# A change to a kernel

A Trainium2 kernel in raw Bass. Each change is traced through the code before it is run; then its result is given, and at the end why.

## The inputs

From the reference program:

~~~python
kernel_name = 'mk_early_fusion_d1_tok_img256_r4_36b31c'
~~~

The reference program's inputs, by name, type and shape:

~~~text
x: float32 [64, 64, 64, 64]
txt: float32 [64, 128, 64]
L0_tok_ln_q_w: float32 [64]
L0_tok_ln_q_b: float32 [64]
L0_tok_Wq: float32 [64, 64]
L0_tok_ln_kv_w: float32 [64]
L0_tok_ln_kv_b: float32 [64]
L0_tok_Wkv: float32 [128, 64]
L0_tok_proj_w: float32 [64, 64]
L0_tok_proj_b: float32 [64]
L0_attn_gamma: float32 [64]
L0_attn_beta: float32 [64]
L0_attn_Wq: float32 [64, 256]
L0_attn_Wk: float32 [64, 256]
L0_attn_Wv: float32 [64, 256]
L0_attn_Wg: float32 [64, 256]
L0_attn_bg: float32 [256]
L0_attn_Wo: float32 [256, 64]
L0_attn_bo: float32 [64]
L0_ffn_route_id: int32 [64]
L0_ffn_Wi: float32 [128, 64]
L0_ffn_bi: float32 [128]
L0_ffn_Wr: float32 [2, 16, 128, 128]
L0_ffn_br: float32 [2, 16, 128]
L0_ffn_Ws: float32 [2, 1, 128, 128]
L0_ffn_bs: float32 [2, 1, 128]
L0_ffn_Wo: float32 [64, 128]
L0_ffn_bo: float32 [64]
~~~

## The kernel

This version passes the check below. Parts that the changes do not touch are left out, as marked.

~~~python
from contextlib import ExitStack
import numpy as np
import concourse.bass as bass
from concourse import mybir
ALU = mybir.AluOpType
ACT = mybir.ActivationFunctionType
AX = mybir.AxisListType.X
F32 = mybir.dt.float32
F16 = mybir.dt.float16
I32 = mybir.dt.int32
NEWTON = 3
ROOT_FACTOR = 0.375
PAIRS, RING = 32, 4
P = 128
# ... lines 15 to 19 left out
def spread(ap, axis, count):
    ap = ap.unsqueeze(axis)
    shape = list(ap.shape)
    shape[axis] = count
    return ap.to_broadcast(shape)
# ... lines 25 to 31 left out
class Memory:
    def __init__(self, nc, stack, prefix=""):
        self.nc, self.stack, self.prefix = nc, stack, prefix
    def sb(self, name, shape, dtype=F32):
        return self.stack.enter_context(self.nc.sbuf_tensor(self.prefix + name, shape, dtype))
    def ps(self, name, shape, dtype=F32):
        return self.stack.enter_context(self.nc.psum_tensor(self.prefix + name, shape, dtype))
    def sem(self, name):
        return self.stack.enter_context(self.nc.semaphore(self.prefix + name))
# ... lines 41 to 43 left out
class SetupWeights:
    LOADS, SPLITS, OTHERS = 11, 8, 5
    FIRST, ALL = 13, 21
    def __init__(self, x, w, k, t, scratch, banks):
        C = 64
        self.x, self.w, self.k, self.bank = x, w, k, banks
# ... lines 50 to 66 left out
        self.vec, self.product, self.weights_moved = t.sem("vec"), t.sem("product"), t.sem("weights_moved")
# ... lines 68 to 94 left out
    def constants(self, pool):
# ... lines 96 to 103 left out
        pool.tensor_copy(self.k.ident16[:], self.k.ident[:]).then_inc(self.made, 1)
    def stepper(self, dve):
        def step(instruction):
            self.steps += 1
            instruction.then_inc(self.vec, 1)
            dve.wait_ge(self.vec, self.steps)
# ... lines 110 to 128 left out
    def prepare_split(self, dve):
# ... lines 130 to 132 left out
        split = [(self.k.w_qk[:, 0].rearrange("p (g a h c) -> p a g h c", g=4, a=2, h=2)[:, n],
# ... lines 134 to 142 left out
    def halves(self, dve, n, dst, src_of, scale=1.0):
        dve.wait_ge(self.product, n + 1)
        dve.tensor_scalar(dst[0:64, 0:64], src_of(0), scale, None, ALU.mult)
        dve.tensor_scalar(dst[64:128, 64:128], src_of(1), scale, None, ALU.mult).then_inc(self.weights_moved, 1)
# ... lines 147 to 154 left out
    def move_part(self, dve, n):
        step = self.stepper(dve)
        def copy(dst, src, scale=1.0):
            dve.wait_ge(self.product, n + 1)
            dve.tensor_scalar(dst, src, scale, None, ALU.mult).then_inc(self.weights_moved, 1)
        bank = self.bank[n % 2]
# ... lines 161 to 183 left out
    def turn_first(self, pe):
        pe.wait_ge(self.made, 2)
        pe.wait_ge(self.vec, self.FIRST)
        pe.transpose(self.next_bank(pe)[:, 0:128], self.wkv2[:].rearrange("p a b -> p (a b)"), self.k.ident[:]).then_inc(self.product, 1)
        pe.transpose(self.next_bank(pe)[:, 0:64], self.wq2[:].rearrange("p a b -> p (a b)"),
                     self.k.ident[0:64, 0:64]).then_inc(self.product, 1)
    def turn_part(self, pe, n):
        bank = self.next_bank(pe)
# ... lines 192 to 202 left out
        else:
            pe.wait_ge(self.vec, self.ALL)
            last = pe.transpose(bank[:, 0:32], self.brs[:], self.k.ident[0:32, 0:32])
        last.then_inc(self.product, 1)
def local_attention(nc, x, w, text_store, zT, k):
    ROOTING = 10
    with ExitStack() as stack:
# ... lines 210 to 224 left out
        top = t.sb("top", [P, 16])
        weight = t.sb("weight", [P, 256])
        inv = [t.sb(f"inv{i}", [P, 16]) for i in range(2)]
# ... lines 228 to 235 left out
        logit, var, half_sq, denom = l_bank[:, 0:256], l_bank[:, 256:324], l_bank[:, 324:392], l_bank[:, 392:408]
# ... lines 237 to 249 left out
        top_ready, shifted, exp_ready = t.sem("top_ready"), t.sem("shifted"), t.sem("exp_ready")
        weight_ready, denom_ready, inv_ready = t.sem("weight_ready"), t.sem("denom_ready"), t.sem("inv_ready")
        v_mm, wv_done, agg_part, agg_ready = t.sem("v_mm"), t.sem("wv_done"), t.sem("agg_part"), t.sem("agg_ready")
# ... lines 253 to 289 left out
        with nc.Block() as block:
# ... lines 291 to 320 left out
            def _(pool):
# ... lines 322 to 343 left out
                def normalise(u, half):
# ... lines 345 to 347 left out
                    pool.tensor_tensor(agg_n[:].rearrange("p (g d) -> p g d", d=8),
                                       agg[:].rearrange("p (g d) -> p g d", d=8),
                                       spread(inv[half][:], 2, 8), ALU.mult).then_inc(agg_n_ready, 1)
                def weigh_text(r):
# ... lines 352 to 354 left out
                    pool.tensor_tensor(part, part, spread(k.gamma_row[:], 1, 2), ALU.mult).then_inc(text_weighted, 1)
                    pool.wait_ge(text_weighted, r + 1)
                    pool.tensor_tensor(part, part, spread(k.beta_row[:], 1, 2), ALU.add).then_inc(text_done, 1)
                def second_text_part(m):
                    pool.wait_ge(text_hi, m + 1)
                    pool.tensor_tensor(text_split[m][:, :, 1, :], k.h_tok[:, 16 * m:16 * m + 16, 2, :], text_split[m][:, :, 0, :],
                                       ALU.subtract).then_inc(text_split_ready, 1)
# ... lines 362 to 380 left out
            def _(act):
                load_half(act, x, k, 0, 0, 0)
                load_half(act, x, k, 0, 0, 1)
                def reorder(r, slot, half, i):
                    s2 = slot % 2
                    act.wait_ge(x_loaded[s2][half], 16 * (r // 2) + 16)
                    if i == 0:
                        wait(act, v_mm, 8 * (r - RING) + 4 * half + 4)
# ... lines 389 to 393 left out
                def square_pixels(r, slot, half, img, part):
# ... lines 395 to 397 left out
                    bank = square_banks(r, half, part)[img]
# ... lines 399 to 410 left out
                def affine_means(r):
# ... lines 412 to 414 left out
                    act.activation(q_hatT[:], q_bank[:, 0:256], ACT.Identity, bias=k.lnq_b[:, 0:1],
                                   scale=k.lnq_w[:, 0:1]).then_inc(q_hatT_ready, 1)
                def move_queries(r, slot):
                    wait(act, kq_done, 8 * (r - 2) + 8)
                    act.wait_ge(q_mm, r + 1)
                    act.activation(q[slot % 2][:].rearrange("p a b -> p (a b)"), q_bank[:, 256:512], ACT.Copy).then_inc(q_ready, 1)
                def exponential(u):
                    act.wait_ge(shifted, u + 1)
                    act.activation(logit, logit, ACT.Exp).then_inc(exp_ready, 1)
                def turned(u):
                    act.wait_ge(agg_turned, u + 1)
                    wait(act, proj_mm, u)
                    act.activation(aggT[:], token_bank(u)[:, 0:P], ACT.Copy).then_inc(aggT_ready, 1)
                def first_text_part(m):
                    act.wait_ge(text_done, 8 * m + 8)
                    act.wait_ge(feat_done, 2 * PAIRS)
                    act.wait_ge(v_mm, 4 * (2 * PAIRS - 4))
                    act.activation(text_split[m][:, :, 0, :], k.h_tok[:, 16 * m:16 * m + 16, 2, :], ACT.Copy).then_inc(text_hi, 1)
                def move_text(m, a):
                    act.wait_ge(text_turned, 2 * m + a + 1)
                    act.wait_ge(v_mm, 4 * (2 * PAIRS - 6))
                    act.wait_ge(feat_done, 2 * PAIRS)
                    act.activation(zT[:, 16 * m + 8 * a:16 * m + 8 * a + 8, 2 * P:3 * P], text_bank, ACT.Copy).then_inc(text_moved, 1)
                def normalise_text(b):
                    act.wait_ge(text_ready, 1)
                    act.activation(k.h_tok[:, b, 2, :], k.h_tok[:, b, 2, :], ACT.Identity, bias=text_shift[:, b:b + 1],
                                   scale=text_rstd[:, b:b + 1]).then_inc(text_normed, 1)
# ... lines 442 to 510 left out
            def _(pe):
# ... lines 512 to 533 left out
                def prepare_b(r):
                    pe.wait_ge(q_hat_ready, r + 1)
                    for half in range(2):
                        last = pe.transpose(q_bank[:, P * half:P * half + P], q_hat[:, P * half:P * half + P], k.ident[:])
# ... lines 538 to 550 left out
                def values(u, slot, half, i):
                    if u < LATE or 4 * (u - LATE) + i < 3:
                        wait(pe, wv_done, min(4 * u + i, 4 * LATE))
                        if u >= LATE and i > 0:
                            pe.wait_ge(summed_squares[i - 1], 4 * PAIRS)
                    else:
                        pe.wait_ge(wv_done, 4 * u + i - 2)
                    bank = value_bank(u, i)
                    for j in range(4):
                        last = pe.matmul(bank[:, j, :], patches(slot, half, i, j), k.w_v[:],
                                         start=True, stop=True)
                    last.then_inc(v_mm, 1)
# ... lines 563 to 569 left out
                def turn(u):
# ... lines 571 to 573 left out
                    pe.transpose(token_bank(u)[:, 0:P], agg_n[:], k.ident[:]).then_inc(agg_turned, 1)
                def project(u, slot, half):
                    pe.wait_ge(aggT_ready, u + 1)
                    bank = token_bank(u)
                    pe.matmul(bank[:, P:2 * P], aggT[:], k.w_proj[:], start=True, stop=False)
                    pe.matmul(bank[:, P:2 * P], feat_ch[slot][:, half, :], k.mean_ident[:], start=False, stop=True).then_inc(proj_mm, 1)
                def sum_last(half, i):
                    pe.wait_ge(wv_done, 4 * LAST + i + 1)
                    pe.wait_ge(kq_done, 4 * LAST + 4)
                    for n in range(4 * i, 4 * i + 4):
                        last = pe.matmul(last_sum, k.ident[:], wv[half][:, n], start=(n == 0), stop=(n == 15))
                    if i == 3:
                        last.then_inc(last_summed, 1)
                def body(r, slot, halves=(0, 1)):
                    for half in halves:
# ... lines 589 to 596 left out
                        if unit_in(u - 1):
                            values(u - 1, prev, other, 0)
# ... lines 599 to 602 left out
                        if unit_in(u - 1):
                            values(u - 1, prev, other, 1)
                        if unit_in(u):
                            keys(u, slot, half, 3)
                        if unit_in(u - 1):
                            values(u - 1, prev, other, 2)
# ... lines 609 to 618 left out
                        if unit_in(u - 1):
                            values(u - 1, prev, other, 3)
# ... lines 621 to 628 left out
                def empty(slot):
                    values(LAST, at(slot, -1), 1, 0)
                    turn_text(2, 0)
                    values(LAST, at(slot, -1), 1, 1)
                    values(LAST, at(slot, -1), 1, 2)
                    turn_text(2, 1)
                    values(LAST, at(slot, -1), 1, 3)
# ... lines 636 to 645 left out
                pe.wait_ge(setup.vec, 3)
# ... lines 647 to 674 left out
            def _(dve):
# ... lines 676 to 706 left out
                def normalise_means(r, slot):
                    view = "p (g c) -> p g c"
                    dve.wait_ge(rstd_ready, r + 1)
                    dve.scalar_tensor_tensor(out=q_hat[:].rearrange(view, g=4), in0=q_bank[:, 256:512].rearrange(view, g=4),
                                             scalar=ROOT_FACTOR / 16, in1=spread(rstd[slot % 2][:, 32:34].rearrange("p g m -> p (g m)"), 2, 64),
                                             op0=ALU.mult, op1=ALU.mult).then_inc(q_hat_ready, 1)
                def score(u, r, slot, half, i):
                    dve.wait_ge(k_mm, 4 * u + i + 1)
                    dve.wait_ge(q_ready, r + 1)
                    dve.tensor_tensor(kq[:, 4 * i:4 * i + 4, :], k_bank[i % 2][:],
                                      spread(q[slot % 2][:, half, :], 1, 4), ALU.mult).then_inc(kq_done, 1)
                def sum_scores(u, part):
# ... lines 719 to 721 left out
                    dve.tensor_reduce(logit[:, P * part:P * part + P],
                                      kq[:, 8 * part:8 * part + 8].rearrange("p n (h d) -> p (n h) d", d=8), AX, ALU.add).then_inc(logits_raw, 1)
                def scale_logits(u, slot, half):
                    dve.wait_ge(logits_raw, 2 * u + 2)
                    rs = rstd[slot % 2][:, 16 * half:16 * half + 16].rearrange("p g m -> p (g m)")
                    dve.tensor_tensor(logit.rearrange("p (a h) -> p a h", h=8), logit.rearrange("p (a h) -> p a h", h=8),
                                      spread(rs, 2, 8), ALU.mult).then_inc(logits_ready, 1)
                def find_top(u):
                    dve.wait_ge(logits_ready, u + 1)
                    dve.tensor_reduce(top[:], logit.rearrange("p (n g) -> p g n", g=16), AX, ALU.max).then_inc(top_ready, 1)
                def shift(u):
                    dve.wait_ge(top_ready, u + 1)
                    dve.tensor_tensor(logit.rearrange("p (n g) -> p n g", g=16), logit.rearrange("p (n g) -> p n g", g=16),
                                      spread(top[:], 1, 16), ALU.subtract).then_inc(shifted, 1)
                def weights(u, slot, half):
                    dve.wait_ge(exp_ready, u + 1)
                    wait(dve, wv_done, 4 * u)
                    rs = rstd[slot % 2][:, 16 * half:16 * half + 16].rearrange("p g m -> p (g m)")
                    dve.tensor_tensor(weight[:].rearrange("p (a h) -> p a h", h=8), logit.rearrange("p (a h) -> p a h", h=8),
                                      spread(rs, 2, 8), ALU.mult).then_inc(weight_ready, 1)
                def denominators(u):
                    dve.wait_ge(exp_ready, u + 1)
                    dve.tensor_reduce(denom, logit.rearrange("p (n g) -> p g n", g=16), AX, ALU.add).then_inc(denom_ready, 1)
                def invert(u, half):
                    dve.wait_ge(denom_ready, u + 1)
                    wait(dve, agg_n_ready, u - 1)
                    dve.reciprocal(inv[half][:], denom).then_inc(inv_ready, 1)
                def weigh(u, half, i):
                    dve.wait_ge(v_mm, 4 * u + i + 1)
                    dve.wait_ge(weight_ready, u + 1)
                    wait(dve, agg_ready, u - 1)
                    dve.tensor_tensor(wv[half][:, 4 * i:4 * i + 4, :].rearrange("p n (h d) -> p (n h) d", d=8),
                                      value_bank(u, i)[:].rearrange("p n (h d) -> p (n h) d", d=8),
                                      spread(weight[:, 64 * i:64 * i + 64], 2, 8), ALU.mult).then_inc(wv_done, 1)
# ... lines 756 to 788 left out
                def divide_last(half):
# ... lines 790 to 792 left out
                    dve.tensor_tensor(agg_n[:].rearrange("p (g d) -> p g d", d=8), last_sum.rearrange("p (g d) -> p g d", d=8),
                                      spread(inv[half][:], 2, 8), ALU.mult).then_inc(agg_n_ready, 1)
                def body(r, slot, halves=(0, 1)):
                    for half in halves:
# ... lines 797 to 807 left out
                        if now:
                            score(u, r, slot, half, 0)
# ... lines 810 to 818 left out
                        if now:
                            score(u, r, slot, half, 1)
# ... lines 821 to 826 left out
                        if now:
                            score(u, r, slot, half, 2)
# ... lines 829 to 848 left out
                        if now:
                            score(u, r, slot, half, 3)
# ... lines 851 to 865 left out
                score(0, 0, 0, 0, 0)
                for r in range(18, 25):
                    measure_text(r)
                score(0, 0, 0, 0, 1)
                for r in range(25, PAIRS):
                    measure_text(r)
                score(0, 0, 0, 0, 2)
                sum_scores(0, 0)
                score(0, 0, 0, 0, 3)
                text_roots()
                body(0, 0, (1,))
                over_pairs(body, 1)
def tied_scores(nc, zT, h_half, h_stores, h_source, k):
    GROUPS, CHUNKS, TEXT = 16, 12, 4
# ... lines 880 to 894 stand in the diff
        projected, moved_a, moved_v, summed = t.sem("projected"), t.sem("moved_a"), t.sem("moved_v"), t.sem("summed")
        vec, exp_ready, att_turned, att_used = t.sem("vec"), t.sem("exp_ready"), t.sem("att_turned"), t.sem("att_used")
        h_loaded = t.sem("h_loaded")
        PARTS = (2, 0, 1)
        UNITS = [(g, j) for j in PARTS for g in range(4)]
        TURNS, LATE = {2: (4,), 3: (5, 6), 5: (8,), 6: (9,), 7: (10,)}, {4: 7, 8: 11}
        def place(m):
            return PARTS[m // 4], GROUPS * (m % 4)
        def per_token(tile, m):
            j, b = place(m)
            return tile[:].rearrange("p (j b) -> p j b", j=2)[:, j, b:b + GROUPS].unsqueeze(2).to_broadcast([P, GROUPS, 64])
        def move(eng, u, a, done, op):
            eng.wait_ge(projected, 16 * u + a + 1)
            wait(eng, summed, u - 1)
            for kind in range(2):
                last = op(qk[u % 2][:, kind, :, :, 4 * a:4 * a + 4],
                          bank[a % 4][:, :, kind].rearrange("p s h c -> p c h s"))
            last.then_inc(done, 1)
        with nc.Block() as block:
            @block.sync
            def _(sp):
# ... lines 916 to 918 left out
                sp.wait_ge(centred, CHUNKS - TEXT)
# ... lines 920 to 922 left out
            def _(pool):
                for n in range(CHUNKS - TEXT):
                    z = normed[(n + TEXT) % 3]
                    pool.wait_ge(scaled, n + 1)
                    pool.tensor_tensor(z[:], z[:], spread(k.gamma_row[:], 1, GROUPS), ALU.mult).then_inc(weighted, 1)
                    pool.wait_ge(weighted, n + 1)
                    pool.tensor_tensor(z[:], z[:], spread(k.beta_row[:], 1, GROUPS), ALU.add).then_inc(norm_ready, 1)
            @block.tensor
            def _(pe):
                def turn(m):
                    pe.wait_ge(split_ready, m - TEXT + 1)
                    for a in range(2):
                        wait(pe, z_moved, 2 * (m - TEXT - 1) + a + 1)
                        for i in range(8):
                            last = pe.transpose(turn_bank[a][:, i, :], split[m % 2][:, 8 * a + i].rearrange("p s c -> p (s c)"), k.ident16[:])
                        last.then_inc(turned, 1)
                def project(u, part_of):
                    g, j = UNITS[u]
                    for s in range(16 * part_of, 16 * part_of + 16):
                        a = s // 4
                        if s % 16 == 0:
                            wait(pe, z_moved, 2 * (4 * PARTS.index(j) + part_of - TEXT) + 2)
# ... lines 945 to 947 left out
                        for part in range(2):
                            last = pe.matmul(bank[a % 4][:, s % 4].rearrange("p k h c -> p (k h c)"),
                                             zT[:, s, P * j:P * j + P], k.w_qk[:, part, P * g:P * g + P],
# ... lines 951 to 953 left out
                def score_sums(u, first, count):
# ... lines 955 to 958 left out
                    for c in range(first, first + count):
                        for h in range(2):
                            last = pe.matmul(s_bank[64 * h:64 * h + 64, g], q[:, 0, c, h], q[:, 1, c, h],
# ... lines 962 to 964 left out
                pe.matmul(s_bank[:].rearrange("p g t -> p (g t)"), k.ident[0:1, :], k.ident[0:1, 1:2].to_broadcast([1, 256]),
# ... lines 966 to 968 left out
                for u in range(1, len(UNITS)):
                    for n in range(4):
                        if n == 3 and u in LATE:
                            turn(LATE[u])
                        project(u, n)
                    score_sums(u - 1, 0, 16)
                    for m in TURNS.get(u, ()):
# ... lines 976 to 984 stand in the diff
                    wait(act, norm_ready, m - TEXT + 1)
                    wait(act, turned, 2 * (m - TEXT - 1))
                    act.activation(split[m % 2][:, :, 0, :], normed[m % 3][:], ACT.Copy).then_inc(hi_ready, 1)
                def move_turned(m):
                    j, b = place(m)
                    for a in range(2):
                        act.wait_ge(turned, 2 * (m - TEXT) + a + 1)
                        act.activation(zT[:, b + 8 * a:b + 8 * a + 8, P * j:P * j + P], turn_bank[a][:], ACT.Copy).then_inc(z_moved, 1)
                def moves(u, columns):
                    for a in columns:
                        move(act, u, a, moved_a, lambda o, i: act.activation(o, i, ACT.Copy, scale=1.0 / 64))
                moves(0, range(0, 16, 2))
                for u in range(1, len(UNITS)):
# ... lines 998 to 1003 left out
                    else:
                        turns = TURNS.get(u, ())
                        moves(u, (0, 2, 4, 6))
                        for m in turns[:1]:
                            first_part(m)
                        moves(u, (8, 10, 12, 14))
                        for m in turns[1:]:
# ... lines 1011 to 1018 stand in the diff
                def step(instruction):
                    instruction.then_inc(rooting, 1)
                    count[0] += 1
                    dve.wait_ge(rooting, count[0])
                def centre(m):
                    j, b = place(m)
                    if m >= TEXT + 3:
                        dve.wait_ge(split_ready, m - TEXT - 2)
                    dve.tensor_tensor(normed[m % 3][:], k.h_tok[:, b:b + GROUPS, j, :], per_token(mean, m), ALU.subtract).then_inc(centred, 1)
                def scale(m):
                    z = normed[m % 3]
                    dve.wait_ge(centred, m - TEXT + 1)
                    dve.tensor_tensor(z[:], z[:], per_token(rstd, m), ALU.mult).then_inc(scaled, 1)
                def second_part(m):
                    dve.wait_ge(hi_ready, m - TEXT + 1)
                    dve.tensor_tensor(split[m % 2][:, :, 1, :], normed[m % 3][:], split[m % 2][:, :, 0, :],
                                      ALU.subtract).then_inc(split_ready, 1)
# ... lines 1036 to 1051 left out
                def normalise(m):
                    centre(m)
                    scale(m)
# ... lines 1055 to 1065 left out
                scale(4)
                for u in range(2, len(UNITS)):
                    if u == 2:
# ... lines 1069 to 1075 left out
                        scale(6)
                    elif u == 3:
# ... lines 1078 to 1080 left out
                        scale(7)
# ... lines 1082 to 1084 left out
                    elif u == 4:
# ... lines 1086 to 1090 left out
                        scale(8)
                        moves(u, (13, 15))
                    elif u < 8:
# ... lines 1094 to 1096 left out
                        second_part(u + 3)
                        moves(u, (9, 11))
                        scale(u + 4)
                        moves(u, (13, 15))
                    elif u == 8:
                        moves(u, (1, 3))
                        second_part(11)
                        moves(u, range(5, 16, 2))
# ... lines 1105 to 1138 stand in the diff
        rstd = [t.sb(f"ffn_rstd{i}", [P, 2 * CH]) for i in range(2)]
        normed = [t.sb(f"ffn_normed{i}", [P, CH, 64]) for i in range(4)]
        split = [t.sb(f"ffn_split{i}", [P, CH, 2, 64], F16) for i in range(4)]
        v_bank = t.ps("value_bank", [P, 2, 256])
        g_bank = t.ps("gate_bank", [P, 64, CH])
# ... lines 1144 to 1151 stand in the diff
        hi_ready, split_ready, z_turned, z_moved = t.sem("hi_ready"), t.sem("split_ready"), t.sem("z_turned"), t.sem("z_moved")
        h_stored, joined, bias_joined = t.sem("h_stored"), t.sem("joined"), t.sem("bias_joined")
        late_centred, late_split, late_moved = t.sem("late_centred"), t.sem("late_split"), t.sem("late_moved")
        expert_turned, expert_moved = t.sem("expert_turned"), t.sem("expert_moved")
        late_r_bank = g_bank[:].rearrange("p t l -> p (t l)").rearrange("p (l c) -> p l c", c=64)
        late_z_bank = dict(zip(range(19, CHUNKS), [b[:].rearrange("p a b -> p (a b)").bitcast(F16).rearrange("p (l t) -> p l t", t=P)
                                                   for b in (o_bank[2], o_bank[3], v_bank, o_bank[0], o_bank[1])]))
        expert_bank = z_bank[:].rearrange("p l t -> p (l t)").bitcast(F32).rearrange("p (e c) -> p e c", e=4)
        def over_chunks(body):
            for n in range(CHUNKS):
                body(n, n % 2)
        def room(m):
            return m % 2 if m < CHUNKS - 4 else (m + 2) % 4
        def inside(n):
            return 0 <= n < CHUNKS
        z_tokens = zT[:].rearrange("p b l -> p (b l)").rearrange("p (t l) -> p t l", l=192)
        zcols = zT[:].rearrange("p b l -> p (b l)").rearrange("p (t l) -> p l t", l=192)
        z_rows = zT[:].rearrange("p b l -> p (b l)").rearrange("p (t l) -> p t l", l=192)
        with nc.Block() as block:
            @block.sync
            def _(sp):
                sp.dma_start(k.w_exp[:, :, 0:P], experts).then_inc(k.experts_loaded, 16)
                for n in range(0, CHUNKS, 4):
                    sp.wait_ge(added, n + 4)
                    sp.dma_start(h_store[:, n * CH:n * CH + 4 * CH, :], h_half[:, n * CH:n * CH + 4 * CH, :]).then_inc(h_stored, 16)
                sp.wait_ge(h_stored, 16 * (CHUNKS // 4))
            @block.gpsimd
            def _(pool):
                def bias_part(n):
                    part = h_half[:, 64 * n:64 * n + 64, :]
                    pool.tensor_tensor(part, part, spread(k.attn_bo_row[:], 1, 64), ALU.add).then_inc(biased, 1)
                bias_part(0)
                for n in range(2):
                    pool.tensor_tensor(k.w_shared[:, n, :], k.w_shared[:, n, :], k.ident[:], ALU.add).then_inc(joined, 1)
                pool.wait_ge(joined, 2)
                pool.wait_ge(k.experts_loaded, 16)
                for n in range(2):
                    part = k.w_exp[:, 16 * n:16 * n + 16, 0:P]
                    pool.tensor_tensor(part, part, spread(k.w_shared[:, n, :], 1, 16), ALU.add).then_inc(joined, 1)
# ... lines 1191 to 1193 left out
                def second_part(m):
                    pool.wait_ge(hi_ready, m + 1)
                    part = split[room(m)]
                    pool.tensor_tensor(part[:, :, 1, :], normed[room(m)][:], part[:, :, 0, :], ALU.subtract).then_inc(split_ready, 1)
                def centre(m):
                    pool.wait_ge(measured, 4 * m + 4)
                    mean = k.stats[:, 4 * m:4 * m + 4, :, 1].rearrange("p g m -> p (g m)")
                    pool.tensor_tensor(normed[room(m)][:], h_half[:, m * CH:m * CH + CH, :], spread(mean, 2, 64),
                                       ALU.subtract).then_inc(late_centred, 1)
# ... lines 1203 to 1212 left out
            def _(pe):
                def project_values(n, a):
                    wait(pe, v_ready, 4 * n + a)
                    for i in range(2):
                        for part in range(2):
                            last = pe.matmul(v_bank[:, i], zcols[:, n * CH + 2 * a + i, :], k.w_vg[:, part, 0:256],
                                             start=(part == 0), stop=(part == 1))
                    last.then_inc(v_mm, 1)
                def project_gates(n, q):
                    half, side = q // 2, q % 2
                    wait(pe, gate_ready, 4 * n + q)
                    for part in range(2):
                        last = pe.matmul(g_bank[:], k.w_vg[:, part, 256 + P * half:256 + P * half + P],
                                         z_tokens[:, 64 * side:64 * side + 64, n * CH:n * CH + CH],
                                         start=(part == 0), stop=(part == 1))
                    last.then_inc(g_mm, 1)
                def mix(n, par, unit):
                    half, first = unit // 2, unit % 2 * (CH // 2)
                    pe.wait_ge(v_ready, 4 * n + 4)
                    wait(pe, gated_ready, UNITS * (n - 1) + unit + 1)
                    for i in range(CH // 2):
                        for h in range(4):
                            head = 4 * half + h
                            last = pe.matmul(o_bank[unit][32 * h:32 * h + 32, i], v[par][:, first + i, 32 * head:32 * head + 32],
                                             k.att_blocks[:, head], start=True, stop=True)
                    last.then_inc(mixed, 1)
                def output(n, par):
                    pe.wait_ge(gated_ready, UNITS * n + UNITS)
                    bank = r_bank
                    if n == CHUNKS - 1:
                        pe.wait_ge(gate_ready, 4 * CHUNKS)
                        bank = late_r_bank
                    else:
                        wait(pe, added, n)
                    for i in range(CH):
                        for half in range(2):
                            for side in (slice(0, 64), slice(64, 128)):
                                last = pe.matmul(bank[side, i], gatedT[par][:, half, i, side], k.attn_wo[:, half],
                                                 start=(half == 0), stop=(half == 1))
                    last.then_inc(out_mm, 1)
                def turn_experts(a):
                    pe.wait_ge(joined, 3 + a // 4)
                    wait(pe, expert_moved, a)
                    for i in range(4):
                        last = pe.transpose(expert_bank[:, i], k.w_exp[:, 4 * a + i, 0:P], k.ident[:])
                    last.then_inc(expert_turned, 1)
                def turn_normed(m, par):
# ... lines 1260 to 1262 left out
                    wait(pe, z_moved, m)
                    for i in range(CH):
                        last = pe.transpose(z_bank[:, i, :], split[par][:, i].rearrange("p s c -> p (s c)"), k.ident16[:])
                    last.then_inc(z_turned, 1)
                def turn_late(m):
                    for i in range(CH):
                        last = pe.transpose(late_z_bank[m][:, i, :], split[room(m)][:, i].rearrange("p s c -> p (s c)"), k.ident16[:])
# ... lines 1270 to 1277 stand in the diff
                        if a == 2 and inside(n - 2):
                            output(n - 2, par)
                        if a == 3 and inside(n - 6):
                            turn_normed(n - 6, par)
                        if a < 3 and 3 <= n and 3 * (n - 3) + a < 8:
                            turn_experts(3 * (n - 3) + a)
                over_chunks(body)
# ... lines 1285 to 1300 left out
            def _(act):
                def values(n, par, a):
                    act.wait_ge(v_mm, 4 * n + a + 1)
                    wait(act, mixed, 4 * (n - 2) + 4)
                    act.activation(v[par][:, 2 * a:2 * a + 2], v_bank[:], ACT.Copy, scale=1.0 / 64).then_inc(v_ready, 1)
                def open_gates(n, par, q):
                    half, side = q // 2, q % 2
                    act.wait_ge(g_mm, 4 * n + q + 1)
                    wait(act, gated_ready, UNITS * (n - 2) + UNITS)
                    act.activation(gate[par][:, half, 64 * side:64 * side + 64], g_bank[:], ACT.Sigmoid, bias=k.bg_col[:, half:half + 1],
                                   scale=1.0 / 64).then_inc(gate_ready, 1)
                def move_experts(a):
                    act.wait_ge(expert_turned, a + 1)
                    act.activation(k.w_exp[:, 4 * a:4 * a + 4, 0:P], expert_bank, ACT.Copy).then_inc(expert_moved, 1)
                def first_part(m):
                    act.wait_ge(norm_ready, m + 1)
                    if m not in (20, 21):
                        wait(act, z_turned, m - 1 if m < 20 else m - 3)
                    act.activation(split[room(m)][:, :, 0, :], normed[room(m)][:], ACT.Copy).then_inc(hi_ready, 1)
                def move_normed(m):
                    act.wait_ge(z_turned, m + 1)
                    act.activation(z_rows[:, :, m * CH:m * CH + CH], z_bank[:].rearrange("p l t -> p t l"), ACT.Copy).then_inc(z_moved, 1)
                def move_late(m):
                    act.wait_ge(z_turned, m + 1)
# ... lines 1325 to 1332 stand in the diff
                            move_normed(n - 7)
                        if a == 3 and inside(n - 5):
                            first_part(n - 5)
                over_chunks(body)
                move_normed(17)
                first_part(19)
                move_normed(18)
                move_late(19)
                for m in range(20, CHUNKS):
# ... lines 1342 to 1346 left out
            def _(dve):
# ... lines 1348 to 1352 left out
                def multiply(n, par, unit):
                    half, first = unit // 2, unit % 2 * (CH // 2)
                    dve.wait_ge(gate_ready, 4 * n + 2 * half + 2)
                    wait(dve, out_mm, n - 1)
                    dve.wait_ge(mixed, UNITS * n + unit + 1)
                    dve.tensor_tensor(gatedT[par][:, half, first:first + CH // 2], o_bank[unit][:],
                                      gate[par][:, half].rearrange("p t i -> p i t")[:, first:first + CH // 2], ALU.mult).then_inc(gated_ready, 1)
                def add(n):
                    dve.wait_ge(out_mm, n + 1)
                    dve.wait_ge(biased, n // 8 + 1)
                    bank = r_bank[:] if n < CHUNKS - 1 else late_r_bank
                    dve.tensor_tensor(h_half[:, n * CH:n * CH + CH, :], h_half[:, n * CH:n * CH + CH, :], bank, ALU.add).then_inc(added, 1)
                def measure(n, i):
                    dve.wait_ge(added, n + 1)
                    group = n * (CH // 2) + i
                    dve.bn_stats(k.stats[:, group:group + 1].rearrange("p g m s -> p (g m s)"),
                                 h_half[:, n * CH + 2 * i:n * CH + 2 * i + 2, :].rearrange("p m c -> p c m")).then_inc(measured, 1)
                def roots(g, part):
                    if part == 0:
                        dve.wait_ge(measured, 8 * g + 8)
                        step(dve.tensor_scalar(var[:], k.stats[:, CH * g:CH * g + CH, :, 2].rearrange("p g m -> p (g m)"), 1.0 / 64, EPS,
# ... lines 1374 to 1379 left out
                def centre(m):
# ... lines 1381 to 1383 left out
                    dve.tensor_tensor(normed[room(m)][:], h_half[:, m * CH:m * CH + CH, :], spread(mean, 2, 64), ALU.subtract).then_inc(centred, 1)
                def scale(m):
                    dve.wait_ge(centred, m + 1)
                    dve.wait_ge(rstd_ready, m // 2 + 1)
                    dve.tensor_tensor(normed[room(m)][:], normed[room(m)][:], spread(rstd[m // 2 % 2][:, m % 2 * CH:m % 2 * CH + CH], 2, 64),
                                      ALU.mult).then_inc(norm_ready, 1)
                def late_scale(m):
# ... lines 1391 to 1395 left out
                    part = normed[room(m)]
                    dve.tensor_tensor(part[:], part[:], spread(rstd4[:, CH * (m - 20):CH * (m - 20) + CH], 2, 64), ALU.mult).then_inc(norm_ready, 1)
                def late_second_part(m):
                    dve.wait_ge(hi_ready, m + 1)
                    part = split[room(m)]
                    dve.tensor_tensor(part[:, :, 1, :], normed[room(m)][:], part[:, :, 0, :], ALU.subtract).then_inc(late_split, 1)
                def body(n, par):
                    for a in range(4):
                        if inside(n - 4) and n % 2 == 0:
                            roots((n - 4) // 2, a)
                        if inside(n - 1):
                            multiply(n - 1, 1 - par, a)
                        if a == 1 and inside(n - 5):
                            centre(n - 5)
                        if a == 2 and inside(n - 5):
                            scale(n - 5)
# ... lines 1412 to 1419 left out
                scale(19)
# ... lines 1421 to 1424 left out
                dve.wait_ge(measured, 4 * CHUNKS)
# ... lines 1426 to 1431 left out
                for m in range(20, CHUNKS):
# ... lines 1433 to 1436 left out
                dve.tensor_copy(z_rows[:, :, 22 * CH:22 * CH + CH], late_z_bank[22].rearrange("p l t -> p t l")).then_inc(late_moved, 1)
def feed_forward(nc, zT, h_dram, out, k):
    B, L, RING = 64, 384, 4
    with ExitStack() as stack:
# ... lines 1441 to 1445 left out
        bank = [[t.ps(f"ff_bank{n}_{i}", [P, 512]) for i in range(2)] for n in range(4)]
# ... lines 1447 to 1464 left out
        with nc.Block() as block:
# ... lines 1466 to 1491 left out
            def _(pe):
                def layer(n, b, slot):
                    par = slot % 2
                    dst = bank[n][par]
                    wait(pe, relu[n], b - 1)
                    if n == 0:
                        tokens = zT.rearrange("p (b a) l -> p b a l", a=2)[:, bass.ds(b, 1)]
# ... lines 1499 to 1501 left out
                    else:
                        pe.wait_ge(relu[n - 1], b + 1)
                        pe.wait_ge(selected, b + 1)
                        last = pe.matmul(dst[:, 0:L], w_sel[slot][:, n - 1, 0:P], hid[n - 1][par][:], start=True, stop=True)
                    last.then_inc(mm[n], 1)
                def last_layer(b, slot):
                    pe.wait_ge(relu[2], b + 2)
                    wait(pe, final_ready, b - 2)
                    for row in range(2):
                        for j in range(3):
                            for side in range(2):
                                last = pe.matmul(bank[3][slot // 2][64 * side:64 * side + 64, 192 * row + 64 * j:192 * row + 64 * j + 64],
                                                 hid[2][slot + row][:, P * j + 64 * side:P * j + 64 * side + 64], k.ffn_wo[:],
# ... lines 1515 to 1524 left out
            def _(act):
                def relu_of(n, b, slot):
                    par = slot % 2
                    act.wait_ge(mm[n], b + 1)
                    wait(act, mm[n + 1], b - 1 if n == 0 else b - 3)
                    bias = k.bi[:, 0:1] if n == 0 else w_sel[slot][:, n - 1, P:P + 1]
                    act.activation(hid[n][par if n == 0 else slot][:], bank[n][par][:, 0:L], ACT.Relu, bias=bias,
                                   scale=1.0 / 64 if n == 0 else 1.0).then_inc(relu[n], 1)
# ... lines 1533 to 1538 left out
            def _(dve):
                def hidden(b, slot):
                    par = slot % 2
                    dve.wait_ge(mm[1], b + 1)
                    wait(dve, mm[2], b - 1)
                    dve.tensor_scalar(hid[1][par][:], bank[1][par][:, 0:L], w_sel[slot][:, 0, P:P + 1], 0.0,
                                      ALU.add, ALU.max).then_inc(relu[1], 1)
                def finish(b, slot):
                    pair = slot // 2
                    dve.wait_ge(res_ready[pair], count(16, b, slot))
                    dve.tensor_tensor(res[pair][:], res[pair][:], spread(k.ffn_bo_row[:], 1, 6), ALU.add).then_inc(res_biased, 2)
# ... lines 1550 to 1553 left out
                    dve.tensor_tensor(final[pair][:], bank[3][pair][:, 0:384].rearrange("p (j c) -> p j c", j=6),
# ... lines 1555 to 1561 left out
class Kept:
    def __init__(self, m):
        sb = m.sb
        self.ident, self.ident16, self.parity = sb("ident", [P, P]), sb("ident16", [P, P], F16), sb("parity", [P, 2])
# ... lines 1566 to 1571 left out
        self.bg_col, self.attn_wo = sb("bg_col", [P, 2]), sb("attn_wo", [P, 2, 64])
        self.w_qk, self.w_vg = sb("w_qk", [P, 2, 512], F16), sb("w_vg", [P, 2, 512], F16)
        self.wi_hi, self.wi_lo, self.ffn_wo = sb("wi_hi", [P, P], F16), sb("wi_lo", [P, P], F16), sb("ffn_wo", [P, 64])
# ... lines 1575 to 1578 left out
def early_fusion(nc, x, w, out):
    B, L, C = 64, 384, 64
# ... lines 1581 to 1583 left out
    with ExitStack() as outer:
# ... lines 1585 to 1587 left out
        k.h_tok = tokens_buffer[:].rearrange("p (b j c) -> p b j c", j=3, c=C)
        h_half = tokens_buffer[:].rearrange("p (l c) -> p l c", c=C)
        zT = m.sb("zT", [P, B, L], F16)
        room = zT[:].rearrange("p b l -> p (b l)").bitcast(F32)
        with ExitStack() as early:
            t = Memory(nc, early)
            k.x_half = [[room[:, 2048 * (2 * i + n):2048 * (2 * i + n) + 2048] for n in range(2)] for i in range(2)]
            k.first_pixels = room[:, 8192:12288].rearrange("p (i a h w b) -> p i a h w b", i=4, a=2, h=2, b=2)
# ... lines 1596 to 1601 stand in the diff
        tied_output(nc, zT, h_half, h2_dram.rearrange(halves, a=2), w["ffn_Wr"].rearrange("l e o i -> o (l e) i"), k)
        z2 = zT[:].rearrange("p b l -> p (b l)").rearrange("p (t l) -> p t l", t=P)
        feed_forward(nc, z2, h2_dram, out, k)
_OUT = (64, 384, 64)
def kernel(**inputs):
    from concourse import bacc
    from concourse.bass_utils import run_bass_kernel_spmd
    nc = bacc.Bacc("TRN2", target_bir_lowering=False, num_devices=1)
# ... lines 1610 to 1619 left out
~~~

## The check

Each version is built for the chip and then run in the instruction-level simulator with its race detector on. The run must end, and the outputs must be finite and agree with the reference within bounds. A version can fail by a data race, a semaphore race, a deadlock, NaN or inf, wrong values, a read of memory that it has not written, or a refusal by the build. The simulator fills memory that was never written with NaN and refuses most reads of bytes that still belong to an earlier tile.

## Change 1, to the kernel above

~~~diff
--- before.py
+++ after.py
@@ -880,15 +880,19 @@
     with ExitStack() as stack:
         t = Memory(nc, stack)
         var, root, half_sq, rstd, mean = (t.sb(n, [P, 128]) for n in ("attn_var", "attn_root", "attn_half_sq", "attn_rstd", "attn_mean"))
-        normed = [t.sb(f"attn_normed{i}", [P, GROUPS, 64]) for i in range(3)]
-        split = [t.sb(f"attn_split{i}", [P, GROUPS, 2, 64], F16) for i in range(2)]
+        normed = [k.first_room[:, 1024 * i:1024 * i + 1024].rearrange("p (b c) -> p b c", c=64) for i in range(3)]
+        split = [k.first_room[:, 3072:4096].bitcast(F16).rearrange("p (b s c) -> p b s c", s=2, c=64),
+                 t.sb("attn_split1", [P, GROUPS, 2, 64], F16)]
         qk = [t.sb(f"qk{i}", [P, 2, 32, 2, 64]) for i in range(2)]
         score, top, denom, inv = t.sb("score", [P, 4, 64]), t.sb("stop", [P, 4]), t.sb("sdenom", [P, 4]), t.sb("sinv", [P, 4])
         att2 = t.sb("att2", [P, 4, 64, 2])
         bank = [t.ps(f"qk_bank{i}", [P, 4, 2, 2, 32]) for i in range(4)]
         s_bank = t.ps("score_bank", [P, 4, 64])
         turn_bank = [t.ps(f"attn_turn{i}", [P, 8, P], F16) for i in range(2)]
-        t_bank = [b[:].rearrange("p s k h c -> p (s k h c)") for b in bank]
+        att_bank = t.ps("att_bank", [P, 4, P])
+        first_values = [b[:].rearrange("p s k h c -> p (s k h c)").rearrange("p (i c) -> p i c", i=2) for b in bank]
+        first_gates = [b[:].rearrange("p i t -> p (i t)").bitcast(F32).rearrange("p (t l) -> p t l", l=8) for b in turn_bank]
+        z_tokens = zT[:].rearrange("p b l -> p (b l)").rearrange("p (t l) -> p t l", l=192)
         stored, rooting = t.sem("stored"), t.sem("rooting")
         centred, scaled, weighted, norm_ready = t.sem("centred"), t.sem("scaled"), t.sem("weighted"), t.sem("norm_ready")
         hi_ready, split_ready, turned, z_moved = t.sem("hi_ready"), t.sem("split_ready"), t.sem("turned"), t.sem("z_moved")
@@ -976,9 +980,21 @@
                         turn(m)
                     score_sums(u - 1, 16, 16)
                 score_sums(len(UNITS) - 1, 0, 32)
-                pe.wait_ge(vec, 6)
+                pe.wait_ge(z_moved, 2 * (CHUNKS - TEXT))
+                for a in range(4):
+                    for i in range(2):
+                        for part in range(2):
+                            last = pe.matmul(first_values[a][:, i], z_tokens[:, :, 2 * a + i], k.w_vg[:, part, 0:256],
+                                             start=(part == 0), stop=(part == 1))
+                    last.then_inc(k.v_mm, 1)
+                for side in range(2):
+                    for part in range(2):
+                        last = pe.matmul(first_gates[side], k.w_vg[:, part, 256:256 + P], z_tokens[:, 64 * side:64 * side + 64, 0:8],
+                                         start=(part == 0), stop=(part == 1))
+                    last.then_inc(k.g_mm, 1)
+                pe.wait_ge(vec, 5)
                 for g in range(4):
-                    pe.transpose(t_bank[g][:, 0:P], att2[:, g].rearrange("p t a -> p (t a)"), k.ident[:]).then_inc(att_turned, 1)
+                    pe.transpose(att_bank[:, g], att2[:, g].rearrange("p t a -> p (t a)"), k.ident[:]).then_inc(att_turned, 1)
             @block.scalar
             def _(act):
                 def first_part(m):
@@ -1011,8 +1027,19 @@
                             first_part(m)
                         for m in turns:
                             move_turned(m)
-                act.wait_ge(vec, 3)
-                act.activation(score[:], score[:], ACT.Exp).then_inc(exp_ready, 1)
+                def first_value(a):
+                    act.wait_ge(k.v_mm, a + 1)
+                    act.activation(k.first_v[:, 2 * a:2 * a + 2], first_values[a], ACT.Copy, scale=1.0 / 64).then_inc(k.v_ready, 1)
+                first_value(0)
+                first_value(1)
+                act.wait_ge(vec, 2)
+                act.activation(score[:], score[:], ACT.Exp, scale=32 ** -0.5 * 384 ** -0.5).then_inc(exp_ready, 1)
+                first_value(2)
+                first_value(3)
+                for side in range(2):
+                    act.wait_ge(k.g_mm, side + 1)
+                    act.activation(k.first_gate[:, 0, 64 * side:64 * side + 64], first_gates[side], ACT.Sigmoid, bias=k.bg_col[:, 0:1],
+                                   scale=1.0 / 64).then_inc(k.gate_ready, 1)
             @block.vector
             def _(dve):
                 count = [0]
@@ -1105,34 +1132,29 @@
                     else:
                         moves(u, range(1, 16, 2))
                 dve.wait_ge(summed, len(UNITS))
-                scale_of = 32 ** -0.5 * 384 ** -0.5
-                dve.tensor_scalar(score[:], s_bank[:], scale_of, None, ALU.mult).then_inc(vec, 1)
+                dve.tensor_reduce(top[:], s_bank[:], AX, ALU.max).then_inc(vec, 1)
                 dve.wait_ge(vec, 1)
-                dve.tensor_reduce(top[:], score[:], AX, ALU.max).then_inc(vec, 1)
-                dve.wait_ge(vec, 2)
-                dve.tensor_tensor(score[:], score[:], spread(top[:], 2, 64), ALU.subtract).then_inc(vec, 1)
+                dve.tensor_tensor(score[:], s_bank[:], spread(top[:], 2, 64), ALU.subtract).then_inc(vec, 1)
                 dve.wait_ge(exp_ready, 1)
                 dve.tensor_reduce(denom[:], score[:], AX, ALU.add).then_inc(vec, 1)
+                dve.wait_ge(vec, 3)
+                dve.reciprocal(inv[:], denom[:]).then_inc(vec, 1)
                 dve.wait_ge(vec, 4)
-                dve.reciprocal(inv[:], denom[:]).then_inc(vec, 1)
-                dve.wait_ge(vec, 5)
                 for a in range(2):
                     last = dve.tensor_tensor(att2[:, :, :, a], score[:], spread(inv[:], 2, 64), ALU.mult)
                 last.then_inc(vec, 1)
-                for g in range(4):
-                    dve.wait_ge(att_turned, g + 1)
-                    for h in range(2):
-                        last = dve.tensor_tensor(k.att_blocks[:, 2 * g + h].rearrange("p (s a) -> p s a", a=2),
-                                                 spread(t_bank[g][:, 64 * h:64 * h + 64], 2, 2),
-                                                 spread(k.parity[:], 1, 64), ALU.mult)
-                    last.then_inc(att_used, 1)
+                for half in range(2):
+                    dve.wait_ge(att_turned, 2 * half + 2)
+                    dve.tensor_tensor(k.att_blocks[:, 4 * half:4 * half + 4].rearrange("p g (s a) -> p (g s) a", a=2),
+                                      spread(att_bank[:, 2 * half:2 * half + 2].rearrange("p g t -> p (g t)"), 2, 2),
+                                      spread(k.parity[:], 1, 256), ALU.mult).then_inc(att_used, 1)
 def tied_output(nc, zT, h_half, h_store, experts, k):
     CH, CHUNKS = 8, 24
     UNITS = 4
     with ExitStack() as stack:
         t = Memory(nc, stack)
-        v = [t.sb(f"v{i}", [P, CH, 256]) for i in range(2)]
-        gate = [t.sb(f"gate{i}", [P, 2, P, CH]) for i in range(2)]
+        v = [k.first_v, t.sb("v1", [P, CH, 256])]
+        gate = [k.first_gate, t.sb("gate1", [P, 2, P, CH])]
         gatedT = [t.sb(f"gatedT{i}", [P, 2, CH, P]) for i in range(2)]
         var4, root4, half_sq4, rstd4 = (t.sb(n, [P, 4 * CH]) for n in ("ffn_var", "ffn_root", "ffn_half_sq", "ffn_rstd4"))
         var, root, half_sq = var4[:, 0:2 * CH], root4[:, 0:2 * CH], half_sq4[:, 0:2 * CH]
@@ -1144,8 +1166,7 @@
         o_bank = [t.ps(f"o_bank{i}", [P, CH // 2, P]) for i in range(UNITS)]
         r_bank = t.ps("r_bank", [P, CH, 64])
         z_bank = t.ps("z_bank", [P, CH, P], F16)
-        v_mm, g_mm, v_ready = t.sem("v_mm"), t.sem("g_mm"), t.sem("v_ready")
-        gate_ready = t.sem("gate_ready")
+        v_mm, g_mm, v_ready, gate_ready = k.v_mm, k.g_mm, k.v_ready, k.gate_ready
         mixed, gated_ready = t.sem("mixed"), t.sem("gated_ready")
         out_mm, added, biased, measured = t.sem("out_mm"), t.sem("added"), t.sem("biased"), t.sem("measured")
         rooting, rstd_ready, centred, norm_ready = t.sem("rooting"), t.sem("rstd_ready"), t.sem("centred"), t.sem("norm_ready")
@@ -1270,8 +1291,10 @@
                     last.then_inc(z_turned, 1)
                 def body(n, par):
                     for a in range(4):
-                        project_values(n, a)
-                        project_gates(n, a)
+                        if n > 0:
+                            project_values(n, a)
+                        if n > 0 or a > 1:
+                            project_gates(n, a)
                         if a < 2 and inside(n - 1):
                             mix(n - 1, 1 - par, 2 * a)
                             mix(n - 1, 1 - par, 2 * a + 1)
@@ -1325,8 +1348,10 @@
                     act.activation(z_rows[:, :, m * CH:m * CH + CH], late_z_bank[m].rearrange("p l t -> p t l"), ACT.Copy).then_inc(z_moved, 1)
                 def body(n, par):
                     for a in range(4):
-                        values(n, par, a)
-                        open_gates(n, par, a)
+                        if n > 0:
+                            values(n, par, a)
+                        if n > 0 or a > 1:
+                            open_gates(n, par, a)
                         if a < 3 and 3 <= n and 3 * (n - 3) + a < 8:
                             move_experts(3 * (n - 3) + a)
                         if a == 0 and inside(n - 7):
@@ -1596,6 +1621,10 @@
             k.x_loaded = [[t.sem(f"x_loaded{i}_{n}") for n in range(2)] for i in range(2)]
             local_attention(nc, x, w, h_dram[:, 2 * P:3 * P, :], zT, k)
         k.att_blocks = m.sb("att_blocks", [P, 8, P])
+        k.first_room = m.sb("first_room", [P, 4096])
+        k.first_v = k.first_room[:, 0:2048].rearrange("p (l c) -> p l c", c=256)
+        k.first_gate = k.first_room[:, 2048:4096].rearrange("p (h t l) -> p h t l", h=2, l=8)
+        k.v_mm, k.g_mm, k.v_ready, k.gate_ready = m.sem("v_mm"), m.sem("g_mm"), m.sem("v_ready"), m.sem("gate_ready")
         stores = [(h_dram[:, P * j:P * j + P, :].rearrange("b t c -> t b c"), k.h_tok[:, :, j, :]) for j in range(2)]
         tied_scores(nc, zT, h_half, stores, h_dram.rearrange(halves, a=2), k)
         k.w_exp = m.sb("w_exp", [P, 32, P + 1])
~~~

### Trace

1. Hunks in order.
 - tied_scores buffers: `normed[0..2]` and `split[0]` become views of `k.first_room`; `t_bank` goes; `att_bank` [P,4,P], `first_values` (over `bank`), `first_gates` (over `turn_bank`) and `z_tokens` arrive.
 - PE tail: waits `z_moved` 16, eight value matmul pairs, two gate pairs, then `vec` 5 and four transposes into `att_bank`.
 - ACT tail: four `first_value`, Exp with a scale, two Sigmoids.
 - DVE tail: softmax renumbered on `vec`; `att_blocks` made in two instructions.
 - tied_output: `v[0]`, `gate[0]` and four semaphores come from `k`; n = 0 skips all values and gates 0 and 1, on PE and ACT.
 - early_fusion: `first_room` [P,4096], its views and semaphores are allocated.

2. Views. `normed[i]` takes floats 1024i to 1024i+1023 and `split[0]` takes 3072 to 4095, bitcast to 2048 F16 = 16·2·64. `first_v` is 0 to 2047, hence `normed[0]` and `normed[1]`. `first_gate` half 0 is 2048 to 3071, which is `normed[2]`; half 1 is `split[0]`. Space moves rather than grows: 16 KiB leaves tied_scores and 16 KiB leaves tied_output.

3. Can ACT overwrite `normed` while DVE or Pool still uses it? The last users are m = 9, 10, 11 in slots 0, 1, 2. `second_part(m)` raises `split_ready`, `turn(m)` waits on it, and `move_turned` raises `z_moved` twice per chunk. PE executes `pe.wait_ge(z_moved, 2 * (CHUNKS - TEXT))` = 16 before the matmuls that raise `k.v_mm`, and `first_value(a)` waits on that. Sigmoid writes only half 0, after `k.g_mm`. Closed by the wait for 16.

4. Are the value inputs right? zT flat is 384b + L, and the new view is 192t + l with t = 2b + a; tied_output's `zcols` uses the same flat layout. Columns l = 0..7 need tokens 0..7 and 192..199, parts 0 and 1, which are chunks 4 to 11. All are in zT after `z_moved` 16. Each value output is [P,256] and two fill 2 KiB; each group ends before the next begins, so a later start clears only finished bits. Closed.

5. Can PE overwrite `bank` while unit 11 is still read? Each score matmul reads `q[:, 0, c, h]` over all 64 s, and each `move` writes only four s, so the last sums depend on all 16 columns. The waits in `score_sums` are in lines left out; the passing data dependency requires both counters. `turn_bank` readers are ACT's `move_turned`, covered by `z_moved` 16.

6. Does `first_gates` fit one bank? `turn_bank` is 2 KiB, seen as [P,64,8] fp32. It follows the 1 KiB `s_bank`, so without rounding it would straddle. In the passing code 16-bit transposes run between accumulating score sums, and the Trainium skill's PSUM page says such a transpose clears its bank's bits; sharing would have spoiled the scores. So the tiles sit in separate banks: 4 + 1 + 2 + 1 = 8, a full PSUM.

7. `vec` by hand: top 1, subtract 2, ACT Exp after 2, denom 3 after `exp_ready`, reciprocal 4, att2 5. PE waits 5. Exp now computes exp(scale·(s − max)) with positive scale, the same softmax. The subtract has one PSUM input and one SBUF input, which is legal. Deadlock? ACT's first two values need only PE's matmuls, which wait on nothing from DVE; Exp needs `vec` 2, which needs `summed`. No cycle.

8. `att_bank` next. PE: `for g in range(4): pe.transpose(att_bank[:, g], ...).then_inc(att_turned, 1)` with no wait inside the loop. The tile is [P,4,128] fp32 = 2048 bytes per partition, exactly one bank on all four quadrants. DVE at half 0 executes `dve.wait_ge(att_turned, 2)` and reads `att_bank[:, 0:2]`, columns 0 to 255. What stops transposes g = 2 and 3 from writing columns 256 to 511 meanwhile? They follow g = 1 on PE at once; nothing on PE waits on `att_used`, and DVE's half 0 does not wait for 3 or 4. The columns are disjoint, but the bank and the quadrants are the same.

9. The Trainium skill's PSUM page states that a TensorE write and a VectorE read in one bank and quadrant at once collide even at disjoint columns, raising an error, with wrong data for the reader. The removed code had `t_bank[g]`, four different banks, with `dve.wait_ge(att_turned, g + 1)`, so reading g while g+1 was written touched two banks. The visible passing code keeps that discipline: `move` gives ACT the even banks and DVE the odd ones, and `turn_bank[a]` is one bank per step. Half 1 waits 4, so it is safe; half 0 is not. The 128-column transposes of g = 2 and 3 are queued right when the count reaches 2, while DVE reads 256 columns expanded to 512 elements, so overlap is the natural schedule.

10. The `att_blocks` shapes: output [P,256,2], `att_bank` slice spread to [P,256,2], parity spread to [P,256,2]; index 4·half + 2g + h matches the old placement. Shapes are sound.

11. tied_output counts: it enters with `v_mm` 4, `v_ready` 4, `g_mm` 2, `gate_ready` 2. `project_gates(0, 2)` waits `gate_ready` 2; `open_gates(0, 2)` waits `g_mm` 3; `project_values(1, 0)` waits `v_ready` 4. All agree with the carried values. `multiply(0, ..)` waits 2 and 4. Half 1 of `gate[0]` is written there before use.

12. Weighing: the memory reuse, the carried counters and the softmax all close. The remaining fault is the one-bank `att_bank`, read by DVE after two of four transposes while PE still writes the other two with nothing ordering them. The forecast is a PSUM bank conflict. The doubt is whether the detector counts disjoint columns of a bank as the same memory.

Verdict before the run: it fails with a data race (chance of passing: 17 in 100).

### Result

The version failed with a data race.

~~~text
PsumBankConflict: PSUM bank conflict (core 0): DVE READ(att_bank) and the earlier PE WRITE(att_bank) both use PSUM bank 7, partitions 0-31, and nothing orders them: the earlier instruction is PE instruction #9073 and engine DVE is only synchronized with PE instructions through #9071.
Prior Instruction I-21059 :  PE Matmult out=[dt.float32@att_bank_set+384:[[512, 128], [1, 128]]] in=[dt.float32@ident_set:[[128, 128], [1, 128]], dt.float32@att2_set+384:[[512, 128], [1, 128]]] start_tensor_calc=True stop_tensor_calc=True is_transpose=True tile_size=(128, 128) tile_position=(0, 0)  update:S[att_turned]++1
Current Instruction I-21955 : DVE TensorTensor wait:S[att_turned]>=2 out=[dt.float32@att_blocks_set:[[1024, 128], [1, 512]]] in=[dt.float32@att_bank_set:[[512, 128], [1, 256], [0, 2]], dt.float32@parity_set:[[2, 128], [0, 256], [1, 2]]] op=AluOpType.mult  update:S[att_used]++1
~~~

## Trying a fix

Steps 8 and 9 found this fault: DVE I-21955, waiting only for `att_turned` 2, covers PE through #9071, while transpose #9073 (offset 384, g = 3) still writes bank 7. The first read can wait for all four transposes; PSUM is full, so a second bank is not free.

~~~diff
--- before.py
+++ after.py
@@ -1145,5 +1145,5 @@
                 last.then_inc(vec, 1)
                 for half in range(2):
-                    dve.wait_ge(att_turned, 2 * half + 2)
+                    dve.wait_ge(att_turned, 4)
                     dve.tensor_tensor(k.att_blocks[:, 4 * half:4 * half + 4].rearrange("p g (s a) -> p (g s) a", a=2),
                                       spread(att_bank[:, 2 * half:2 * half + 2].rearrange("p g t -> p (g t)"), 2, 2),
~~~

With a wait for 4, both DVE reads of `att_bank` follow the last transpose, and PE writes that bank no more. The four transposes wait on nothing that these reads raise, so no cycle arises, and no space is added. The remaining risk is a fault hidden behind the first one, in the values, gates and counters carried into `tied_output`; the printed counts agree, so a pass is likely. Chance of passing: 88 in 100.

The patched version passed the check.

The run confirms that a wait for 4 removes the conflict and that nothing behind it fails the check; the patched version was not run on a chip. The patch cures the fault and gives up the overlap of half 0 with transposes 2 and 3. "PSUM is full, so a second bank is not free" is too strong: no new tile fits, but `s_bank`, last read by the subtract before `vec` 5, could take two transposes; that was not tried.

## Why change 1 failed

Semaphore waits have to separate TensorE writes from VectorE reads by PSUM bank and quadrant, not by column. The rule comes from the Trainium skill's page "PSUM — Partial Sum Buffer". Before the change, `t_bank[g]` gave each transpose its own bank, so `att_turned` at g + 1 was enough.

The fault is real on a chip where the two accesses overlap: the same page gives `PSUM_COLLISION` and mostly wrong data for the colliding reader. Whether the two accesses overlap on a chip was not tried.

The trace in hindsight. The forecast was right, and steps 8 and 9 decided it.

Step 2's "Space moves rather than grows" holds only for `tied_scores` and `tied_output`. `k.first_room` comes from `m`, as `zT` does, so its 16 KiB also stays allocated during `feed_forward`, where the old buffers were gone; the passing run shows that it fits.

One reason in step 7 is too broad: the value matmuls do depend on DVE, since they follow the wait for `z_moved` 16, which rests on DVE's `second_part` through `split_ready`. That work precedes the softmax in DVE's order, so there is still no cycle. Step 5 rested on left-out lines of `score_sums`, and step 6 inferred the bank placement from the passing code; the message's placement of `att_bank` fits a full eight banks.

The doubt in step 12, whether the detector counts disjoint columns, is settled: it goes by bank and partitions. The patched version passes with the memory reuse, the `vec` counts and the carried counters untouched, which supports steps 3, 7 and 11 in the simulator.

To carry over. When outputs that had one PSUM bank each are packed into one bank, check that each TensorE write to that bank in the quadrants read is ordered before or after the read, since a wait that covers only the columns read can leave a bank conflict with the remaining TensorE writes.
